# A change to a kernel

A Trainium2 kernel in Tile for eight cores. Each change is traced through the code before it is run; then its result is given, and at the end why.

## The inputs

From the reference program:

~~~python
kernel_name = 'mk_adaln_d1_jaxref_r8_2598e1'
~~~

The reference program's inputs, by name, type and shape, before any split over the cores:

~~~text
L0_attn_x: bfloat16 [16, 256, 256]
L0_attn_w0: bfloat16 [2, 128, 128]
L0_attn_w1: bfloat16 [2, 128, 128]
L0_attn_w2: bfloat16 [2, 128, 128]
L0_attn_W_qkv: bfloat16 [256, 768]
L0_attn_W_lr: bfloat16 [256, 6]
L0_attn_b_lr: bfloat16 [6]
L0_attn_W_proj: bfloat16 [256, 256]
L0_attn_onorm_w: bfloat16 [128]
L0_ffn_gate_w: bfloat16 [64, 256]
L0_ffn_w_gate: bfloat16 [64, 176, 256]
L0_ffn_w_up: bfloat16 [64, 176, 256]
L0_ffn_w_down: bfloat16 [64, 256, 176]
L0_ffn_sh_gate: bfloat16 [352, 256]
L0_ffn_sh_up: bfloat16 [352, 256]
L0_ffn_sh_down: bfloat16 [256, 352]
L0_c: bfloat16 [16, 256]
L0_wmod: bfloat16 [256, 1536]
~~~

## The kernel

This version passes the check below. Parts that the changes do not touch are left out, as marked.

~~~python
import concourse.bass as bass
from concourse import mybir
from concourse.libnrt import PhysicalAddress, get_dma_mask_from_physical, logical_to_physical_core_id
F32 = mybir.dt.float32
BF = mybir.dt.bfloat16
I32 = mybir.dt.int32
CUT = 32
NOV = 128 - CUT
ALU = mybir.AluOpType
ACT = mybir.ActivationFunctionType
AX = mybir.AxisListType
GROUPS = [list(range(8))]
NSA, NSB, NSC = 3.4375, -4.78125, 2.03125
# ... lines 14 to 19 left out
    def tile(self, t, tag, bufs):
        h = self.slots.setdefault(tag, [])
        if len(h) >= bufs:
            self.prev[t.tensor.name] = h[-bufs]
        h.append(t.tensor.name)
# ... lines 25 to 72 left out
def kernel(tc, ins, outs):
    nc = tc.nc
    V, S, G, T, Y = nc.vector, nc.scalar, nc.gpsimd, nc.tensor, nc.sync
    out = outs[0]
    pid = nc.vector.partition_id()
    pidy = nc.sync.partition_id()
    from contextlib import ExitStack
    ctx = ExitStack()
    C = ctx.enter_context(tc.sbuf_pool(name="const", bufs=1))
    def ct(shape, dt, name):
        return C.tile(shape, dt, name=name, tag=name)
    xt = ct([128, 4, 256], BF, "xt")
    cT = ct([128, 2, 2], BF, "cT")
    EV = ctx.enter_context(tc.sbuf_pool(name="every", bufs=2))
    wmod = EV.tile([128, 2, 1536], BF, name="wmod", tag="ev", bufs=2)
    actx = ExitStack()
    W = actx.enter_context(tc.sbuf_pool(name="stage", bufs=1))
    def at(shape, dt, name, bufs=1):
# ... lines 91 to 94 left out
    wn = {w: ct([128, 2, 128], BF, f"w{w}n") for w in range(3)}
    wp = ct([128, 2, 256], BF, "wp")
    onw = ct([128, 1], BF, "onw")
    gwn = ct([64, 256], BF, "gwn")
# ... lines 99 to 101 left out
    S.dma_start(out=cT[:, :, 0], in_=ins["L0_c"][0].rearrange("(k p) -> p k", p=128), allow_slow_non_contiguous=True)
    S.dma_start(out=wmod[:, :, 0:512], in_=wmv[:, :, 0:512])
    Y.dma_start(out=xt[0:64], in_=ins["L0_attn_x"][0].rearrange("(i c) d -> c i d", c=64))
    Y.dma_start(out=cT[:, :, 1], in_=ins["L0_c"][1].rearrange("(k p) -> p k", p=128), allow_slow_non_contiguous=True)
    Y.dma_start(out=xt[64:128], in_=ins["L0_attn_x"][1].rearrange("(i c) d -> c i d", c=64))
# ... lines 107 to 109 left out
    for w in (0, 2, 1):
        Y.dma_start(out=wn[w][:], in_=ins[f"L0_attn_w{w}"][:, :, :].rearrange("h p m -> p h m"))
    def late_loads():
        Y.dma_start(out=wmod[:, :, 512:1536], in_=wmv[:, :, 512:1536])
        Y.dma_start(out=wp[:], in_=ins["L0_attn_W_proj"][:, :].rearrange("(h p) m -> p h m", p=128))
        Y.dma_start(out=onw[:], in_=ins["L0_attn_onorm_w"][:].unsqueeze(1), allow_slow_non_contiguous=True)
        Y.dma_start(out=gwn[:], in_=ins["L0_ffn_gate_w"][:, :])
        for j, src in enumerate(("L0_ffn_sh_gate", "L0_ffn_sh_up")):
            Y.dma_start(out=shn[:, j, 0:2], in_=ins[src][0:256, :].rearrange("(r p) d -> p r d", p=128))
# ... lines 119 to 124 stand in the diff
        if fn is mm or fn == T.transpose:
            return ("PE", (a[0], [a[1], a[2]]), "mm"), (fn, a), k
        name = fn.__name__
        ins = [k[q] for q in ("in_", "in0", "in1", "in_to_replace", "in_values", "scale", "scalar", "scalar1") if q in k and hasattr(k[q], "tensor")]
        out = k["out"] if "out" in k else a[0]
        if k.get("op") is ALU.pow:
            name = "pow"
        if name == "scalar_tensor_tensor":
            name = "stt"
        return (ENG[id(fn.__self__)], (out, ins), name), (fn, a), k
# ... lines 135 to 137 left out
    def run(g):
        for op in g:
            if callable(op):
                op()
            elif op is not None:
                issue(op)
    def merge(streams):
        live = [[g, pen, None, al] for g, pen, al in streams]
        while live:
            call = None
            with tc.manual_schedule(engines=set(TYP.values())):
                while live and call is None:
                    best = None
                    for st_ in list(live):
                        if st_[2] is None:
                            try:
                                st_[2] = next(st_[0])
                            except StopIteration:
                                live.remove(st_)
                                continue
                        if isinstance(st_[2], float):
                            st_[1], st_[2] = st_[2], None
                            again = True
                            continue
                        if st_[2] is None:
                            continue
                        if callable(st_[2]):
                            key = -1.0
                        else:
                            t0_, t1_ = MG.look(st_[2])
                            key = t0_ + st_[1] + (st_[3] * (t1_ - t0_) if len(st_) > 3 else 0.0)
                        if best is None or key < best[0]:
                            best = (key, st_)
                    if best is None:
                        continue
                    op, best[1][2] = best[1][2], None
                    if callable(op):
                        call = op
                    else:
                        MG.put(op)
                        issue(op)
            if call is not None:
                call()
# ... lines 181 to 184 left out
    idb = ct([128, 128], BF, "idb")
    G.memset(idb[:], 0.0)
    G.affine_select(out=idb[:], in_=idb[:], compare_op=ALU.not_equal, fill=1.0, base=0, pattern=[[-1, 128]], channel_multiplier=1)
# ... lines 188 to 194 left out
    aI = ct([128, 384], BF, "aI")
    bI = ct([128, 128], BF, "bI")
    iota = ct([128, 32], BF, "iota")
    ltab = ct([128, 8, 8], F32, "ltab")
    def consts2():
        G.memset(bdo[:], 0.0)
# ... lines 201 to 209 stand in the diff
        G.memset(mBL[:], 0.0)
        G.memset(mBL[0:64, 64:128], 1.0)
        G.tensor_tensor(out=mLE[:], in0=bdo[:], in1=mBL[:], op=ALU.add)
        G.iota(out=iota[:], pattern=[[1, 32]], base=0, channel_multiplier=0, allow_small_or_imprecise_dtypes=True)
        G.memset(ltab[:], 0.0)
        for r in range(1, 8):
            G.memset(ltab[:, r, 0:r], 1.0)
    modb = ct([128, 6, 256], F32, "modb")
    qkvT, qkn, LL, Kst = {}, {}, {}, {}
    lr = ct([128, 4, 2, 3], F32, "lr")
# ... lines 220 to 225 left out
    K = actx.enter_context(tc.sbuf_pool(name="work", bufs=1))
    def wt(shape, dt, name, bufs=1):
        t = K.tile(shape, dt, name=name, tag=name, bufs=bufs)
        MG.tile(t[:], name, bufs)
        return t
    pctx = ExitStack()
    PS = pctx.enter_context(tc.psum_pool(name="psA", bufs=1))
    def pp(shape, dt, name, tag, bufs=1):
        t = PS.tile(shape, dt, name=name, tag=tag, bufs=bufs)
        MG.tile(t[:], "ps" + tag, bufs)
        return t
    def pG(name, h):
        return pp([128, 3, 128], F32, name, f"G{h}", 2)
    def pS(shape, dt, name):
        return pp(shape, dt, name, "S")
    def pO_(shape, dt, name):
        return pp(shape, dt, name, "O")
    def pC(shape, dt, name, h=0):
# ... lines 244 to 270 stand in the diff
        for j in (2, 5):
            yield OP(V.tensor_scalar, out=sgn[:], in0=modb[:, j], scalar1=0.0, scalar2=2.0, op0=ALU.is_ge, op1=ALU.mult)
            yield OP(V.scalar_tensor_tensor, out=modb[:, j], in0=modb[:, j], scalar=-1.0, in1=modb[:, j], op0=ALU.mult, op1=ALU.max)
            yield OP(V.tensor_scalar, out=modb[:, j], in0=modb[:, j], scalar1=0.25, scalar2=None, op0=ALU.max)
            yield OP(V.scalar_tensor_tensor, out=modb[:, j], in0=sgn[:], scalar=-1.0, in1=modb[:, j], op0=ALU.add, op1=ALU.mult)
    def layernorm(src, sh, sc, out_ap, tag, lo=None, E=None):
        st = wt([128, 6], F32, "st", 2)
        yield OP(V.bn_stats, out=st[:], in_=src)
        mv = wt([128, 2], F32, "mv", 2)
        yield OP(V.bn_aggr, out=mv[:], in_=st[:])
        ve = wt([128, 1], F32, "ve", 2)
        yield OP(V.tensor_scalar, out=ve[:], in0=mv[:, 1:2], scalar1=1e-5, scalar2=None, op0=ALU.add)
        rs = wt([128, 1], F32, "rs", 2)
        yield OP(G.tensor_tensor, out=rs[:], in0=ve[:], in1=mhalf[:, 0:1], op=ALU.pow)
        z = wt([128, 256], F32, "z", 2)
        yield OP(V.tensor_scalar, out=z[:], in0=src, scalar1=mv[:, 0:1], scalar2=rs[:, 0:1], op0=ALU.subtract, op1=ALU.mult)
        if lo is None:
            yield OP(V.tensor_tensor, out=z[:], in0=z[:], in1=modb[:, sc], op=ALU.mult)
            yield OP(V.tensor_tensor, out=out_ap, in0=z[:], in1=modb[:, sh], op=ALU.add)
        else:
            yield OP(E.tensor_tensor, out=z[:], in0=z[:], in1=modb[:, sc], op=ALU.mult)
            yield OP(E.tensor_tensor, out=z[:], in0=z[:], in1=modb[:, sh], op=ALU.add)
# ... lines 293 to 306 stand in the diff
    bv = blr[:].rearrange("p (i h) -> p h i", h=2)
    for k in range(2):
        S.copy(out=wl2[:, k, :, 0:2], in_=wv[:, k, :, 0:3:2])
        S.copy(out=wl2[:, k, :, 2:3], in_=wv[:, k, :, 1:2])
# ... lines 311 to 342 stand in the diff
    def stageB(ci):
        qkvT[ci] = at([128, 6, 128], BF, "qkvT", 4)
        qkn[ci] = at([128, 6, 128], BF, "qkn", 2)
        LL[ci] = at([128, 2, 3, 128], BF, "LL", 2)
        Kst[ci] = Kbuf[ci % 2]
        sg = wt([128, 6, 128], F32, "sgq")
        qk = qkn[ci]
        for a, b in ((0, 4), (4, 6)):
            pq = pS([128, b - a, 128], F32, f"pq{a}")
# ... lines 352 to 360 stand in the diff
        yield OP(V.tensor_scalar, out=n[:], in0=n[:], scalar1=1e-5, scalar2=None, op0=ALU.add)
        yield OP(V.reciprocal, out=n[:], in_=n[:])
        yield OP(V.tensor_tensor, out=qk[:, 0:4], in0=sg[:, 0:4], in1=n[:].unsqueeze(2).to_broadcast([128, 4, 128]), op=ALU.mult)
        pt = pS([128, 6, 128], BF, "pt6")
# ... lines 365 to 370 stand in the diff
        for b in range(2):
            sl = slice(64 * b, 64 * b + 64)
            yield OP(S.copy, out=Kst[ci][sl, :, 0:2, sl], in_=pg[sl, 0:2, sl].unsqueeze(2).to_broadcast([64, 2, 2, 64]))
            yield OP(S.copy, out=Kst[ci][sl, :, 2, sl], in_=pg[sl, 2:4, sl])
    def stageB2(ci):
        for h in range(2):
            dg = wt([128, 3, 128], BF, "dg")
            yield OP(G.tensor_tensor, out=dg[:], in0=idb[:].unsqueeze(1).to_broadcast([128, 3, 128]),
                            in1=lr[:, ci, h].unsqueeze(2).to_broadcast([128, 3, 128]), op=ALU.mult)
            pll = pS([128, 3, 128], F32, "pll")
# ... lines 381 to 394 stand in the diff
        yield OP(V.tensor_tensor, out=sq[:], in0=Rt[:], in1=Rt[:], op=ALU.mult)
        pn = pC([128, 4], F32, "pn", h)
        for i in range(2):
            for b in range(2):
                yield OP(mm, pn[:, 2 * i + b:2 * i + b + 1], sq[:, b, i, :], ones[:, 0:1])
        n6 = wt([128, 6], F32, f"nn6{h}")
        yield OP(V.reduce_sum, out=n6[:, 4:6], in_=sq[:, :, 2], axis=AX.X)
# ... lines 402 to 406 left out
        yield OP(G.tensor_tensor, out=n6b[:], in0=n6[:], in1=half[:, 0:6], op=ALU.pow)
        return n6b
    w0n = ct([128, 2, 6], F32, "w0n")
    iw0n = ct([128, 2, 6], F32, "iw0n")
    def norms0(h):
# ... lines 412 to 419 stand in the diff
        if sc is None:
            yield OP(S.copy, out=dst, in_=src)
        else:
            yield OP(S.activation, out=dst, in_=src, func=ACT.Copy, scale=sc)
    def gate(h, ci, R):
        pg = pG("pg", h)
        for i in range(2):
            for b in range(2):
                yield OP(mm, pg[:, i, 64 * b:64 * b + 64], R[:, b, i], qkvT[ci][:, 2 + h, 64 * b:64 * b + 64])
        return pg
    def step(ci, h, R, sig, pg):
        vT = qkvT[ci][:, 4 + h]
        if sig is not None:
            vs = wt([128, 128], BF, f"vTs{h}")
            yield OP(V.tensor_tensor, out=vs[:].rearrange("p (b c) -> p b c", b=2), in0=vT.rearrange("p (b c) -> p b c", b=2),
                     in1=sig["s"][:, 4:6].unsqueeze(2).to_broadcast([128, 2, 64]), op=ALU.mult)
            vT = vs[:]
        for b in range(2):
            yield OP(mm, pg[:, 2, 64 * b:64 * b + 64], R[:, b, 2], vT[:, 64 * b:64 * b + 64])
        s = wt([128, 128], BF, f"s{h}")
        gh = wt([128, 2, 128], BF, f"gh{h}")
        if sig is None:
            yield OP(S.activation, out=s[:], in_=pg[:, 0], func=ACT.Sigmoid)
            yield OP(V.tensor_copy, out=gh[:], in_=pg[:, 0:2])
        else:
            for b in range(2):
                yield OP(S.activation, out=s[:, 64 * b:64 * b + 64], in_=pg[:, 0, 64 * b:64 * b + 64], func=ACT.Sigmoid, scale=sig["s"][:, b:b + 1])
            yield OP(V.tensor_tensor, out=gh[:].rearrange("p i (b c) -> p (i b) c", b=2), in0=pg[:, 0:2].rearrange("p i (b c) -> p (i b) c", b=2),
                     in1=sig["s"][:, 0:4].unsqueeze(2).to_broadcast([128, 4, 64]), op=ALU.mult)
        dhh = wt([128, 128], BF, f"dhh{h}")
        yield OP(V.tensor_tensor, out=dhh[:], in0=pg[:, 2], in1=gh[:, 1], op=ALU.mult)
        sgm = wt([128, 128], BF, f"sgm{h}")
        yield OP(V.tensor_tensor, out=sgm[:], in0=gh[:, 0], in1=s[:], op=ALU.mult)
        T3 = wt([128, 3, 128], BF, f"T3{h}")
        u = wt([128, 128], BF, f"u{h}")
        yield OP(V.scalar_tensor_tensor, out=u[:], in0=s[:], scalar=-1.0, in1=sgm[:], op0=ALU.add, op1=ALU.mult)
        yield OP(V.tensor_tensor, out=T3[:, 1], in0=pg[:, 2], in1=sgm[:], op=ALU.mult)
        yield OP(V.tensor_tensor, out=u[:], in0=s[:], in1=u[:], op=ALU.subtract)
        yield OP(V.tensor_tensor, out=T3[:, 2], in0=sgm[:], in1=gh[:, 1], op=ALU.mult)
        yield OP(V.tensor_tensor, out=T3[:, 0], in0=dhh[:], in1=u[:], op=ALU.mult)
        if sig is None:
            Ts = T3
        else:
            Ts = wt([128, 2, 128], BF, f"T3s{h}")
            yield OP(G.tensor_tensor, out=Ts[:].rearrange("p i (b c) -> p (i b) c", b=2), in0=T3[:, 0:2].rearrange("p i (b c) -> p (i b) c", b=2),
                     in1=sig["inv"][:, 0:4].unsqueeze(2).to_broadcast([128, 4, 64]), op=ALU.mult)
# ... lines 466 to 471 stand in the diff
        yield OP(V.tensor_tensor, out=pr[:], in0=Kd[:], in1=Kst[ci][:, h], op=ALU.mult)
        ptr = pC([128, 8], F32, "ptr", h)
        for j in range(3):
            yield OP(mm, ptr[:, j:j + 1], pr[:, j], ones[:, 0:1])
        tr = wt([128, 3], F32, f"tr{h}")
        yield OP(V.tensor_copy, out=tr[:], in_=ptr[:, 0:3])
# ... lines 478 to 484 left out
        yield OP(V.tensor_scalar, out=n3[:], in0=ptr[:, 4:7], scalar1=0.0, scalar2=None, op0=ALU.max)
        n3b = wt([128, 3], F32, f"n3b{h}")
        yield OP(G.tensor_tensor, out=n3b[:], in0=n3[:], in1=half[:, 0:3], op=ALU.pow)
# ... lines 488 to 490 left out
        pN = pC([128, 3, 128], BF, "pN", h)
        for j in (2, 0, 1):
            yield OP(T.transpose, pN[:, j], (T3 if j == 2 else Ts)[:, j], idb[:])
        dn = wt([128, 3, 128], BF, f"dn{h}")
        yield OP(V.tensor_scalar, out=n3b[:], in0=n3b[:], scalar1=1e-7, scalar2=None, op0=ALU.add)
        inv = wt([128, 3], F32, f"inv{h}")
        yield OP(V.reciprocal, out=inv[:], in_=n3b[:])
        i2 = wt([128, 3], F32, f"i2{h}")
        yield OP(V.tensor_tensor, out=i2[:], in0=inv[:], in1=inv[:], op=ALU.mult)
        MT = wt([128, 3, 128], BF, f"MT{h}")
        cM = wt([128, 3, 128], BF, f"cM{h}")
        yield OP(V.scalar_tensor_tensor, out=cM[:], in0=pM[:], scalar=NSC, in1=i2[:].unsqueeze(2).to_broadcast([128, 3, 128]), op0=ALU.mult, op1=ALU.mult)
        for j in range(3):
            yield OP(S.activation, out=MT[:, j], in_=pMT[:, j], func=ACT.Copy, scale=i2[:, j:j + 1])
        for j in range(3):
            yield OP(S.activation, out=dn[:, j], in_=pN[:, j], func=ACT.Copy, scale=lr[:, ci, h, j:j + 1])
        pP = pG("pP", h)
        yield OP(mm, flat(pP[:]), idb[:], aI[:, 0:384], start=True, stop=False)
        for j in range(3):
            yield OP(mm, pP[:, j], MT[:, j], bI[:], start=False, stop=False)
            yield OP(mm, pP[:, j], MT[:, j], cM[:, j], start=False, stop=True)
        Pm = wt([128, 3, 128], BF, f"Pm{h}")
        yield from cp(Pm[:], pP[:])
        if sig is not None:
            R1s = wt([128, 2, 128], BF, f"R1s{h}")
            yield OP(G.tensor_tensor, out=R1s[:], in0=R[:, :, 2], in1=sig["s"][:, 4:6].unsqueeze(2).to_broadcast([128, 2, 128]), op=ALU.mult)
            sig["sq"] = wt([128, 4], F32, f"sqs{h}", bufs=2)
            yield OP(G.tensor_tensor, out=sig["sq"][:], in0=sig["s"][:, 0:4], in1=sig["s"][:, 0:4], op=ALU.mult)
# ... lines 519 to 525 left out
        yield from cp(L1[:], pL[:])
# ... lines 527 to 530 left out
        yield from cp(NT[:], pNT[:], NSC)
# ... lines 532 to 537 left out
        yield from vfill(pW, bI[:])
# ... lines 539 to 541 left out
        yield from cp(W1[:], pW[:], 1.0 / NSC)
        pTV = pG("pTV", h)
        yield from vfill(pTV, aI[:, 0:128])
# ... lines 545 to 548 left out
        yield OP(V.tensor_tensor, out=PU[:], in0=pPU[:], in1=inv[:].unsqueeze(2).to_broadcast([128, 3, 128]), op=ALU.mult)
# ... lines 550 to 552 left out
        yield from cp(TV[:], pTV[:])
        Rn = wt([128, 2, 3, 128], BF, f"R{h}", bufs=3)
        for b in range(2):
            pX = pG("pX", h)
            yield OP(mm, flat(pX[:, 0:2]), idb[:], flat(R[:, b, 0:2]), start=True, stop=False)
            yield OP(mm, pX[:, 2], idb[:], R[:, b, 2] if sig is None else R1s[:, b], start=False, stop=False)
# ... lines 559 to 562 left out
            if b == 0:
                yield OP(S.copy, out=Rn[:, b], in_=pX[:])
# ... lines 565 to 567 left out
        if ci < 3 and ("B", ci + 1) in flags:
            pgn = yield from gate(h, ci + 1, Rn)
        n6 = yield from norms(h, Rn, None if sig is None else sig["sq"][:])
        isn = wt([128, 6], F32, f"invs{h}", bufs=2)
        yield OP(V.scalar_tensor_tensor, out=isn[:], in0=n6[:], scalar=1e-5, in1=iw0n[:, h] if sig is None else sig["iw0s"][:], op0=ALU.add, op1=ALU.mult)
        sn = wt([128, 6], F32, f"sig{h}", bufs=4)
        yield OP(V.reciprocal, out=sn[:], in_=isn[:])
        nw = {"s": sn, "inv": isn}
        states[ci, h] = (Rn, nw)
        flags.add(("X", ci, h))
        if ci < 3:
            while ("B", ci + 1) not in flags:
                yield None
            if pgn is None:
                pgn = yield from gate(h, ci + 1, Rn)
# ... lines 583 to 589 left out
    def onehot(E, q, ci):
        return OP(E.tensor_tensor, out=Sgs[q][:, ci], in0=posm[:, ci, 8 * q:8 * q + 8].unsqueeze(2).to_broadcast([128, 8, 32]),
                  in1=iota[:].unsqueeze(1).to_broadcast([128, 8, 32]), op=ALU.is_equal)
    def counts():
        pc = pS([128, 320], F32, "pc")
        for cj in range(4):
            yield OP(mm, pc[:, 0:64], ones[:], sel[:, cj], start=(cj == 0), stop=(cj == 3))
        yield OP(V.tensor_copy, out=cnt[:], in_=pc[:, 0:64])
        for cj in range(4):
            yield OP(mm, pc[0:1, 64 + 64 * cj:128 + 64 * cj], ones[:, 0:1], sel[:, cj])
        states["pc"] = pc
    def opath(ci, R, sig):
# ... lines 602 to 605 left out
        po = pO_([128, 2, 2, 128], F32, "po")
        for h in range(2):
            for i in range(2):
                for b in range(2):
                    yield OP(mm, po[:, h, i, 64 * b:64 * b + 64], R[h][:, b, i], qkvT[ci][:, h, 64 * b:64 * b + 64])
        for h in range(2):
            yield OP(V.tensor_tensor, out=gh[:, h].rearrange("p i (b c) -> p (i b) c", b=2), in0=po[:, h].rearrange("p i (b c) -> p (i b) c", b=2),
                            in1=sig[h]["s"][:, 0:4].unsqueeze(2).to_broadcast([128, 4, 64]), op=ALU.mult)
        yield OP(S.activation, out=s[:], in_=gh[:, :, 0], func=ACT.Sigmoid)
        if ci == 3:
            flags.add("s3")
        yield OP(V.tensor_tensor, out=sT[:], in0=gh[:, :, 0], in1=gh[:, :, 1], op=ALU.mult)
        yield OP(V.tensor_tensor, out=sT[:], in0=sT[:], in1=s[:], op=ALU.mult)
        pw = pO_([128, 2, 2, 128], BF, "pw1")
        for b in range(2):
            for h in range(2):
                yield OP(T.transpose, pw[:, h, b], R[h][:, b, 2], idb[:])
        w1 = wt([128, 2, 2, 128], BF, "w1nat")
        yield OP(S.copy, out=w1[:], in_=pw[:])
        po2 = pO_([128, 2, 128], F32, "po2")
# ... lines 626 to 629 left out
        for h in range(2):
            yield OP(V.tensor_tensor, out=oT[:, h].rearrange("p (b c) -> p b c", b=2), in0=po2[:, h].rearrange("p (b c) -> p b c", b=2),
                            in1=sig[h]["s"][:, 4:6].unsqueeze(2).to_broadcast([128, 2, 64]), op=ALU.mult)
        osq = wt([128, 2, 128], BF, "osq")
        yield OP(V.tensor_tensor, out=osq[:], in0=oT[:], in1=oT[:], op=ALU.mult)
        pms = pO_([128, 2], F32, "pms")
        for h in range(2):
            yield OP(mm, pms[:, h:h + 1], osq[:, h], ones[:, 0:1])
        rs = wt([128, 2], F32, "ors", 2)
        yield OP(V.tensor_scalar, out=rs[:], in0=pms[:], scalar1=1.0 / 128, scalar2=1e-5, op0=ALU.mult, op1=ALU.add)
        yield OP(G.tensor_tensor, out=rs[:], in0=rs[:], in1=mhalf[:, 0:2], op=ALU.pow)
        pa = pO_([128, 2, 256], F32, "pa")
        for h in range(2):
            yield OP(mm, pa[:, h], oT[:, h], wp[:, h, :])
        t0 = wt([128, 256], F32, "t0")
        yield OP(S.activation, out=t0[:], in_=pa[:, 0], func=ACT.Copy, scale=rs[:, 0:1])
        yield OP(V.scalar_tensor_tensor, out=t0[:], in0=pa[:, 1], scalar=rs[:, 1:2], in1=t0[:], op0=ALU.mult, op1=ALU.add)
        yield OP(E.tensor_tensor, out=t0[:], in0=t0[:], in1=modb[:, 2], op=ALU.mult)
        yield OP(E.tensor_tensor, out=x1[:, ci], in0=t0[:], in1=xt[:, ci], op=ALU.add)
        lo = wt([128, 256], BF, "h2lo")
        yield from layernorm(x1[:, ci], 3, 4, h2[:, ci], "l2", lo=lo[:], E=E)
        pt = pO_([128, 4, 128], BF, "pt4")
        for k in range(2):
            yield OP(T.transpose, pt[:, k], h2[:, ci, 128 * k:128 * k + 128], idb[:])
            yield OP(T.transpose, pt[:, 2 + k], lo[:, 128 * k:128 * k + 128], idb[:])
        yield OP(V.tensor_copy, out=h2T[:, :, 128 * ci:128 * ci + 128], in_=pt[:, 0:2])
        loT = wt([128, 2, 128], BF, "loT")
        yield OP(S.copy, out=loT[:], in_=pt[:, 2:4])
        pl = pO_([128, 64], F32, "plg")
        for k in range(2):
            yield OP(mm, pl[:], h2T[:, k, 128 * ci:128 * ci + 128], gwT[:, k, :], start=(k == 0), stop=False)
        for k in range(2):
            yield OP(mm, pl[:], loT[:, k, :], gwT[:, k, :], start=False, stop=(k == 1))
        yield OP(V.tensor_copy, out=lg[:, ci], in_=pl[:])
        yield OP(V.max, out=mx[:, ci], in_=lg[:, ci])
        if ci == 3:
            flags.add("lg3")
        m6 = wt([128, 8], F32, "m6", 2)
        yield OP(V.tensor_copy, out=m6[:, 0:6], in_=mx[:, ci, 0:6])
        yield OP(V.tensor_copy, out=m6[:, 6:7], in_=mx[:, ci, 0:1])
        yield OP(V.tensor_copy, out=m6[:, 7:8], in_=mx[:, ci, 0:1])
        rep = wt([128, 64], F32, "rep")
        yield OP(V.match_replace, out=rep[:], in_to_replace=m6[:], in_values=lg[:, ci], imm_value=-3.0e38)
        yield OP(V.tensor_tensor, out=sel[:, ci], in0=rep[:], in1=lg[:, ci], op=ALU.not_equal)
        ppo = pO_([128, 64], F32, "pp")
        yield OP(mm, ppo[:], mLT[:], sel[:, ci])
        posf = wt([128, 64], F32, "posf")
        if ci == 3:
            yield from counts()
# ... lines 679 to 688 stand in the diff
    wl = {}
    def load_pair(p):
        wgn = at([128, 2, 256], BF, "wgn", 2)
        wun = at([128, 2, 256], BF, "wun", 2)
        wgt = at([48, 2, 256], BF, "wgt", 2)
        wut = at([48, 2, 256], BF, "wut", 2)
        wdn = at([128, 2, 2, 176], BF, "wdn", 2)
        es = bass.ds(pidy * 8 + 2 * p, 2)
# ... lines 697 to 702 left out
    def prep_pair(p, pp_):
# ... lines 704 to 709 left out
        for i in range(2):
# ... lines 711 to 713 left out
            for k in range(2):
                ks = slice(128 * k, 128 * k + 128)
                b0 = 352 * k
                yield OP(T.transpose, pe[:, b0:b0 + 128], wgn[:, e, ks], idb[:])
                yield OP(T.transpose, pe[:, b0 + 128:b0 + 256], wun[:, e, ks], idb[:])
                t0, t1 = (wgt, wut) if i == 0 else (wut, wgt)
                yield OP(T.transpose, pe[:, b0 + 256:b0 + 304], t0[:, e, ks], idb[0:48, 0:48])
                yield OP(T.transpose, pe[:, b0 + 304:b0 + 352], t1[:, e, ks], idb[0:48, 0:48])
                yield OP(T.transpose, pe[:, 704 + 128 * k:832 + 128 * k], wdn[:, k, e, 0:128], idb[:])
            cpy = S.copy
# ... lines 724 to 727 left out
            for k in range(2):
                yield OP(T.transpose, pdt[64 * i:64 * i + 48, 128 * k:128 * k + 128], wdn[:, k, e, 128:176], idb[:])
            yield OP(S.copy, out=stg[64 * i:64 * i + 48, DT:DT + 256], in_=pdt[64 * i:64 * i + 48, :])
        stgs[p] = stg
    stgs = {}
    def bcast(p, pool, tag, bufs):
        every[p] = pool.tile([128, 8, SW], BF, name=f"every{p}", tag=tag, bufs=bufs)
        with tc.collective(replica_groups=GROUPS, shared_outs=[every[p][:]], sems=1) as cc:
            (recv,) = cc.sems
            inc = cc.remote_dma_broadcast_einops(every[p][:], stgs[p][:], remote_sem=recv, repeat="R p f -> S p R f")
            cc.wait_inc(recv, inc, acquire=[every[p][:]])
    def prep_shared():
        for j in range(2):
            pe = pS([128, 704], BF, "psh")
            for k in range(2):
                for r in range(3):
                    n = 128 if r < 2 else 96
                    yield OP(T.transpose, pe[:, 352 * k + 128 * r:352 * k + 128 * r + n], shn[0:n, j, r, 128 * k:128 * k + 128], idb[0:n, 0:n])
            yield OP(V.tensor_copy, out=shT[:, j].rearrange("p a b -> p (a b)"), in_=pe[:])
        pe = pS([128, 3, 256], BF, "pshd")
        for r in range(3):
            n = 128 if r < 2 else 96
            for k in range(2):
                yield OP(T.transpose, pe[0:n, r, 128 * k:128 * k + 128], shdn[:, k, 128 * r:128 * r + n], idb[:])
        yield OP(V.tensor_copy, out=shdT[:, 0:2], in_=pe[:, 0:2])
# ... lines 753 to 770 stand in the diff
        yield 0.24
        yield from prep_pair(0, pO_)
        yield lambda: (load_pair(2), bcast(0, EV, "ev", 2))
        for ci in range(4):
            while ("X", ci, 0) not in flags or ("X", ci, 1) not in flags:
                yield None
            yield 0.039
            yield from opath(ci, [states[ci, 0][0], states[ci, 1][0]], [states[ci, 0][1], states[ci, 1][1]])
            flags.add(("O", ci))
            if ci < 3:
                for q in range(2):
                    yield onehot(V, q, ci)
            yield 0.24
            if ci == 0:
                yield from prep_pair(1, pO_)
                yield lambda: (load_pair(3), bcast(1, EV, "ev", 2))
    def exps(cis):
        for ci in cis:
# ... lines 789 to 794 stand in the diff
            yield 0.1
            yield from stageB(ci)
            yield from stageB2(ci)
            flags.add(("B", ci))
        yield 0.24
        yield from prep_shared()
        yield from prep_pair(2, pS)
        while ("X", 3, 1) not in flags:
            yield None
        yield from prep_pair(3, pS)
        while ("O", 2) not in flags or "s3" not in flags:
            yield None
        yield from exps(range(3))
        while "lg3" not in flags:
            yield None
        yield from exps([3])
# ... lines 811 to 822 stand in the diff
        inc = cc.remote_dma_broadcast_einops(call[:], cnt[:], remote_sem=recv, repeat="R p f -> S p R f")
        cc.wait_inc(recv, inc, acquire=[call[:]])
    for q in range(2):
        issue(onehot(V, q, 3))
    gp = pO_([128, 4, 64], F32, "gp")
    for ci in range(4):
# ... lines 829 to 834 stand in the diff
    MP = ctx.enter_context(tc.sbuf_pool(name="moe", bufs=1, reuse_waits="tile"))
    def mt(shape, dt, name):
        return MP.tile(shape, dt, name=name, tag=name)
    def mw(shape, dt, name, bufs=2):
        return MP.tile(shape, dt, name=name, tag=name, bufs=bufs)
    bcast(2, MP, "ev2", 1)
# ... lines 841 to 844 left out
    def pB(shape, dt, name):
        return PM.tile(shape, dt, name=name, tag="B", bufs=6)
# ... lines 847 to 850 left out
    st = {}
    def softmax():
        G.tensor_tensor(out=ex[:], in0=ex[:], in1=sel[:], op=ALU.mult)
        V.reduce_sum(out=sm[:], in_=ex[:], axis=AX.X)
        V.scalar_tensor_tensor(out=sm[:], in0=Z[:], scalar=1e-20, in1=sm[:], op0=ALU.mult, op1=ALU.add)
        V.reciprocal(out=sm[:], in_=sm[:])
    def capacity():
        t8 = mt([128, 8, 64], F32, "t8")
        G.tensor_tensor(out=t8[:], in0=call[:], in1=lrow[:].unsqueeze(2).to_broadcast([128, 8, 64]), op=ALU.mult)
        V.reduce_sum(out=base[:], in_=t8[:].rearrange("p r e -> p e r"), axis=AX.X)
    def capacity2():
        G.tensor_tensor(out=gpos[:], in0=gpos[:], in1=base[:].unsqueeze(1).to_broadcast([128, 4, 64]), op=ALU.add)
        V.scalar_tensor_tensor(out=ex[:], in0=gpos[:], scalar=768.0, in1=ex[:], op0=ALU.is_lt, op1=ALU.mult)
        for ci in range(4):
# ... lines 865 to 873 left out
        S.activation(out=sl[0:n], in_=ps[0][0:n], func=ACT.Silu)
        V.tensor_tensor(out=hsT[0:n, r], in0=ps[1][0:n], in1=sl[0:n], op=ALU.mult)
    def shared_down():
        for ci in range(4):
# ... lines 878 to 881 left out
    def moeA(gp_):
        if gp_ < 2:
            Sg = Sgs[gp_]
        else:
            Sg = C.tile([128, 4, 8, 32], BF, name="Sg", tag="Sg", bufs=2)
            V.tensor_tensor(out=Sg[:], in0=posm[:, :, 8 * gp_:8 * gp_ + 8].unsqueeze(3).to_broadcast([128, 4, 8, 32]),
                            in1=iota[:].unsqueeze(1).unsqueeze(1).to_broadcast([128, 4, 8, 32]), op=ALU.is_equal)
        xg = mw([128, 2, 4, 256], BF, "xg", 2)
        for hf in range(2):
            for c2 in range(2):
# ... lines 892 to 895 left out
                (S.copy if hf == 0 or (gp_ < 2 and c2 == 1) else V.tensor_copy)(out=xg[:, hf, 2 * c2:2 * c2 + 2], in_=px[:])
        for g in (2 * gp_, 2 * gp_ + 1):
            st[g] = dict(xg=xg, Sg=Sg, o=128 * (g % 2))
    def moeT(g):
        d = st[g]
        o = 4 * (g % 2)
        Sw = mw([128, 4, 4, 32], BF, "Sw", 2)
        G.tensor_tensor(out=Sw[:], in0=d["Sg"][:, :, o:o + 4, :], in1=wq[:, :, 4 * g:4 * g + 4].unsqueeze(3).to_broadcast([128, 4, 4, 32]), op=ALU.mult)
        ST = mw([128, 4, 128], BF, "ST", 4)
        ps = pB([128, 4, 128], BF, "pst")
        for ci in range(4):
            T.transpose(ps[:, ci], Sw[:, ci].rearrange("t e s -> t (e s)"), idb[:])
        V.tensor_copy(out=ST[:], in_=ps[:])
# ... lines 909 to 912 left out
    def moeB(g):
        d = st[g]
# ... lines 915 to 923 left out
        S.activation(out=sg0[:], in_=pg0[:], func=ACT.Silu)
        hT0 = mw([128, 4, 128], BF, "hT0", 4)
        V.tensor_tensor(out=hT0[:], in0=pu0[:], in1=sg0[:], op=ALU.mult)
# ... lines 927 to 934 left out
    def downs(g, ci, o):
        d = st[g]
# ... lines 937 to 942 left out
    def combine(g, ci, Og):
        mm(yy[ci // 2][:, ci % 2], st[g]["ST"][:, ci, :], Og, start=False, stop=(g == 15))
    def moeC(g):
        Og = mw([128, 4, 256], BF, "Og", 2)
        for c2 in range(2):
# ... lines 948 to 950 left out
            (S.copy if c2 == 0 else V.tensor_copy)(out=Og[:, 2 * c2:2 * c2 + 2], in_=pO[:])
        for ci in range(4):
            combine(g, ci, Og[:, ci, :])
    with tc.manual_schedule(engines=set(TYP.values())):
# ... lines 955 to 966 left out
    def overflow():
# ... lines 968 to 971 left out
        for ci in range(4):
            mm(pcn[:, ci], ones[:, 0:1], sel[:, ci])
        S.copy(out=cnt4, in_=pcn[:])
        V.reduce_max(out=key, in_=cnt4.rearrange("o c e -> o e c"), axis=AX.X)
        V.tensor_scalar(out=nov, in0=key, scalar1=CUT + 0.5, scalar2=None, op0=ALU.is_ge)
        V.reduce_sum(out=nof, in_=nov, axis=AX.X)
        noi = mt([1, 1], I32, "noi")
        V.tensor_copy(out=noi[:], in_=nof)
        G.iota(out=io, pattern=[[1, 128]], base=0, channel_multiplier=0, allow_small_or_imprecise_dtypes=True)
        V.scalar_tensor_tensor(out=key, in0=key, scalar=64.0, in1=io[0:1, 0:64], op0=ALU.mult, op1=ALU.add)
# ... lines 982 to 985 left out
        V.tensor_copy(out=ids[:], in_=srt)
        V.tensor_scalar(out=ids[:], in0=ids[:], scalar1=63, scalar2=None, op0=ALU.bitwise_and)
        xt8 = mt([128, 2, 4, 64], F32, "t8")
        posn, wqn = xt8[:, 0], xt8[:, 1]
        for ci in range(4):
            V.tensor_scalar(out=nat_in(posn[:, ci]), in0=perm_out(posm[:, ci]), scalar1=-CUT, scalar2=None, op0=ALU.add)
            V.tensor_copy(out=nat_in(wqn[:, ci]), in_=perm_out(wq[:, ci]))
        n = nc.values_load(noi[0:1, 0:1], min_val=0, max_val=64)
        with tc.For_i(0, n, 1) as i:
            e = nc.values_load(ids[0:1, bass.ds(i, 1)], engines=[mybir.EngineType.SP, mybir.EngineType.DVE], min_val=0, max_val=63)
            one_expert(e, posn, wqn, io)
    def one_expert(e, posn, wqn, io):
# ... lines 998 to 1002 left out
        for j, src in enumerate(("L0_ffn_w_gate", "L0_ffn_w_up")):
            Y.dma_start(out=raw[:, j, 0], in_=ins[src][bass.ds(e, 1), 0:128, :].rearrange("e f d -> f (e d)"))
            Y.dma_start(out=raw[0:48, j, 1], in_=ins[src][bass.ds(e, 1), 128:176, :].rearrange("e f d -> f (e d)"))
        for h in range(2):
            Y.dma_start(out=rawd[:, h], in_=ins["L0_ffn_w_down"][bass.ds(e, 1), 128 * h:128 * h + 128, :].rearrange("e p f -> p (e f)"))
        pe = pB([128, 2, 352], BF, "xpe")
        for k in range(2):
            for j in range(2):
                T.transpose(pe[:, k, 128 * j:128 * j + 128], raw[:, j, 0, 128 * k:128 * k + 128], idb[:])
                T.transpose(pe[:, k, 256 + 48 * j:304 + 48 * j], raw[0:48, j, 1, 128 * k:128 * k + 128], idb[0:48, 0:48])
        wT = xb[:, 0:704].rearrange("p (a b) -> p a b", a=2)
        S.copy(out=wT, in_=pe[:])
        pd = pB([128, 2, 256], BF, "xpd")
        for h in range(2):
            T.transpose(pd[:, 0, 128 * h:128 * h + 128], rawd[:, h, 0:128], idb[:])
            T.transpose(pd[0:48, 1, 128 * h:128 * h + 128], rawd[:, h, 128:176], idb[:])
        wd = xa[:, 1376:1888].rearrange("p (a b) -> p a b", a=2)
        S.copy(out=wd[:, 0], in_=pd[:, 0])
        S.copy(out=wd[0:48, 1], in_=pd[0:48, 1])
        Se = mt([128, 2, 4, NOV], BF, "xSe")
        V.tensor_tensor(out=Se[:, 0], in0=posn[:, :, bass.ds(e, 1)].to_broadcast([128, 4, NOV]),
                        in1=io[:, 0:NOV].unsqueeze(1).to_broadcast([128, 4, NOV]), op=ALU.is_equal)
        V.tensor_tensor(out=Se[:, 1], in0=Se[:, 0], in1=wqn[:, :, bass.ds(e, 1)].to_broadcast([128, 4, NOV]), op=ALU.mult)
        xe = xb[:, 704:704 + 8 * NOV].rearrange("p (a b c) -> p a b c", a=2, b=4)
        for hf in range(2):
# ... lines 1028 to 1030 left out
            S.copy(out=xe[:, hf], in_=px[:])
# ... lines 1032 to 1042 left out
        for ci in range(4):
            T.transpose(pst[0:NOV, ci], Se[:, 1, ci], idb[:])
        S.copy(out=STe[0:NOV], in_=pst[0:NOV])
        for ci in range(4):
# ... lines 1047 to 1049 left out
            S.copy(out=Oe[0:NOV, ci], in_=po[0:NOV])
# ... lines 1051 to 1069 left out
        V.tensor_tensor(out=tmp[:], in0=yy[ci // 2][:, ci % 2], in1=modb[:, 5], op=ALU.mult)
        V.tensor_tensor(out=fin[:, ci], in0=tmp[:], in1=x1[:, ci], op=ALU.add)
    last = range(12, 16)
    for ci in range(4):
# ... lines 1074 to 1088 left out
    with tc.collective(replica_groups=GROUPS, shared_outs=[fall[:]], sems=4) as cc:
        for arm in tc.SwitchCoreId([TYP["Pool"], TYP["Activation"], mybir.EngineType.SP], n=128):
            rank = arm.logical % 8
            first = logical_to_physical_core_id(arm.logical - rank)
            if rank:
                pa = PhysicalAddress.from_phys(first)
                mask = get_dma_mask_from_physical(arm.pa.phys, first)
                for ci in range(4):
                    cc.remote_dma(fall[:, ci, rank - 1], fin[:, ci], remote_sem=cc.sems[ci], pid=pa.pnc, routing_id=pa.rid, dma_engine_mask=mask)
# ... lines 1098 to 1108 left out
~~~

## The check

Each version is built for the chip and then run in the instruction-level simulator with its race detector on. The run must end, and the outputs must be finite and agree with the reference within bounds. A version can fail by a data race, a semaphore race, a deadlock, NaN or inf, wrong values, a read of memory that it has not written, or a refusal by the build. The simulator fills memory that was never written with NaN and refuses most reads of bytes that still belong to an earlier tile. Tile gives a tile its slot at its first write; tiles of one tag take their slots in the order in which the code first writes them, while other ready work may be reordered; a deadlock over slots is found when the kernel is built.

## Change 1, to the kernel above

~~~diff
--- before.py
+++ after.py
@@ -119,6 +119,9 @@
             Y.dma_start(out=shn[0:96, j, 2], in_=ins[src][256:352, :])
         Y.dma_start(out=shdn[:], in_=ins["L0_ffn_sh_down"][:, :].rearrange("(h p) f -> p h f", p=128))
     MG = Merge()
+    flags = set()
+    states = {}
+    warm = ct([128, 1], F32, "warm")
     ENG = {id(V): "DVE", id(S): "Activation", id(G): "Pool", id(T): "PE"}
     TYP = {"DVE": mybir.EngineType.DVE, "Activation": mybir.EngineType.Activation, "Pool": mybir.EngineType.Pool, "PE": mybir.EngineType.PE}
     def OP(fn, *a, **k):
@@ -201,9 +204,6 @@
         G.memset(bdo[0:64, 0:64], 1.0)
         G.memset(bdo[64:128, 64:128], 1.0)
         G.tensor_copy(out=bdof[:], in_=bdo[:])
-        for j in range(3):
-            V.tensor_scalar(out=aI[:, j * 128:j * 128 + 128], in0=idb[:], scalar1=NSA, scalar2=None, op0=ALU.mult)
-        V.tensor_scalar(out=bI[:], in0=idb[:], scalar1=NSB, scalar2=None, op0=ALU.mult)
     def consts3():
         G.memset(mLT[:], 1.0)
         G.affine_select(out=mLT[:], in_=mLT[:], compare_op=ALU.is_gt, fill=0.0, base=0, pattern=[[1, 128]], channel_multiplier=-1)
@@ -244,27 +244,12 @@
         return pp(shape, dt, name, f"C{h}")
     def mm(o, l, r, start=True, stop=True):
         T.matmul(o, l, r, start=start, stop=stop, skip_group_check=True)
-    with tc.high_priority(40000):
-        cs = ct([128, 2, 2], F32, "cs")
-        S.activation(out=cs[:], in_=cT[:], func=ACT.Sigmoid)
-        cf = ct([128, 2, 2], F32, "cf")
-        V.tensor_tensor(out=cf[:], in0=cs[:], in1=cT[:], op=ALU.mult)
-        chl = [ct([128, 2, 2], BF, "chi"), ct([128, 2, 2], BF, "clo")]
-        V.tensor_copy(out=chl[0][:], in_=cf[:])
-        V.tensor_tensor(out=chl[1][:], in0=cf[:], in1=chl[0][:], op=ALU.subtract)
-        csb = K.tile([128, 2, 2, 128], BF, name="csb", tag="csb", bufs=1)
-        for q in range(2):
-            for b in range(2):
-                V.tensor_copy(out=csb[:, q, :, 64 * b:64 * b + 64], in_=chl[q][:, :, b:b + 1].to_broadcast([128, 2, 64]))
     def modmm(j):
-        pm = (pS if j == 0 else pO_)([128, 512], F32, "pm")
+        pm = pO_([128, 512], F32, "pm")
         for q in range(2):
             for k in range(2):
                 yield OP(mm, pm[:], csb[:, q, k, :], wmod[:, k, 512 * j:512 * j + 512], start=(q + k == 0), stop=(q + k == 2))
         yield OP(S.copy, out=modb[:, 2 * j:2 * j + 2, :].rearrange("p a b -> p (a b)"), in_=pm[:])
-    with tc.high_priority(40000):
-        run(modmm(0))
-        V.tensor_scalar(out=modb[:, 1], in0=modb[:, 1], scalar1=1.0, scalar2=None, op0=ALU.add)
     def modclamp():
         yield OP(V.tensor_scalar, out=modb[:, 4], in0=modb[:, 4], scalar1=1.0, scalar2=None, op0=ALU.add)
         sgn = wt([128, 256], F32, "t0")
@@ -293,14 +278,10 @@
             yield OP(S.copy, out=out_ap, in_=z[:])
             yield OP(E.tensor_tensor, out=lo, in0=z[:], in1=out_ap, op=ALU.subtract)
     R = [wt([128, 2, 3, 128], BF, f"R{h}", bufs=3) for h in range(2)]
-    pw = pS([128, 2, 128], BF, "pw")
-    for h in range(2):
-        T.transpose(pw[:, h], wn[1][:, h, :], idb[:])
     for h in range(2):
         for b in range(2):
             S.copy(out=R[h][:, b, 0], in_=wn[0][:, h])
             S.copy(out=R[h][:, b, 1], in_=wn[2][:, h])
-            V.tensor_copy(out=R[h][:, b, 2], in_=pw[:, h])
     wl2 = ct([128, 2, 2, 3], BF, "wl2")
     bl2 = ct([128, 2, 3], F32, "bl2")
     wv = wlr[:].rearrange("p k (i h) -> p k h i", h=2)
@@ -311,32 +292,75 @@
     G.tensor_scalar(out=bl2[:, :, 0:2], in0=bv[:, :, 0:3:2], scalar1=LR0, scalar2=None, op0=ALU.add)
     G.tensor_scalar(out=bl2[:, :, 2:3], in0=bv[:, :, 1:2], scalar1=LR0, scalar2=None, op0=ALU.add)
     h1T = at([128, 2, 512], BF, "h1T")
-    def stageA():
-        st = K.tile([128, 4, 6], F32, name="st4", tag="st4", bufs=1)
-        mv = K.tile([128, 4, 2], F32, name="mv4", tag="mv4", bufs=1)
+    rs = wt([128, 4], F32, "rs4")
+    mv = K.tile([128, 4, 2], F32, name="mv4", tag="mv4", bufs=1)
+    pl4 = pO_([128, 4, 6], F32, "pl")
+    def tileA(ci):
+        z = wt([128, 256], F32, "z", 2)
+        yield OP(V.scalar_tensor_tensor, out=z[:], in0=xt[:, ci], scalar=mv[:, ci, 0:1], in1=modb[:, 1], op0=ALU.subtract, op1=ALU.mult)
+        h1 = wt([128, 256], BF, "h1", 2)
+        yield OP(V.scalar_tensor_tensor, out=h1[:], in0=z[:], scalar=rs[:, ci:ci + 1], in1=modb[:, 0], op0=ALU.mult, op1=ALU.add)
+        pt = pC([128, 2, 128], BF, "pt")
+        for k in range(2):
+            yield OP(T.transpose, pt[:, k], h1[:, 128 * k:128 * k + 128], idb[:])
+        yield OP(S.copy, out=h1T[:, :, 128 * ci:128 * ci + 128], in_=pt[:])
+        for k in range(2):
+            yield OP(mm, pl4[:, ci], h1T[:, k, 128 * ci:128 * ci + 128], wl2[:, k].rearrange("p h i -> p (h i)"), start=(k == 0), stop=(k == 1))
+    st = K.tile([128, 4, 6], F32, name="st4", tag="st4", bufs=1)
+    ve = wt([128, 4], F32, "ve4")
+    with tc.high_priority(40000), tc.manual_schedule(engines=set(TYP.values())):
+        cs = ct([128, 2, 2], F32, "cs")
+        S.activation(out=cs[:], in_=cT[:], func=ACT.Sigmoid)
+        cf = ct([128, 2, 2], F32, "cf")
+        V.tensor_tensor(out=cf[:], in0=cs[:], in1=cT[:], op=ALU.mult)
+        chl = [ct([128, 2, 2], BF, "chi"), ct([128, 2, 2], BF, "clo")]
+        V.tensor_copy(out=chl[0][:], in_=cf[:])
+        V.tensor_tensor(out=chl[1][:], in0=cf[:], in1=chl[0][:], op=ALU.subtract)
+        csb = K.tile([128, 2, 2, 128], BF, name="csb", tag="csb", bufs=1)
+        for q in range(2):
+            for b in range(2):
+                V.tensor_copy(out=csb[:, q, :, 64 * b:64 * b + 64], in_=chl[q][:, :, b:b + 1].to_broadcast([128, 2, 64]))
+        pm = pS([128, 512], F32, "pm")
+        for q in range(2):
+            for k in range(2):
+                mm(pm[:], csb[:, q, k, :], wmod[:, k, 0:512], start=(q + k == 0), stop=(q + k == 2))
         for ci in range(4):
             V.bn_stats(out=st[:, ci], in_=xt[:, ci])
         for ci in range(4):
             V.bn_aggr(out=mv[:, ci], in_=st[:, ci])
-        ve = wt([128, 4], F32, "ve4")
         V.tensor_scalar(out=ve[:], in0=mv[:, :, 1], scalar1=1e-5, scalar2=None, op0=ALU.add)
-        rs = wt([128, 4], F32, "rs4")
         G.tensor_tensor(out=rs[:], in0=ve[:], in1=mhalf[:, 0:4], op=ALU.pow)
-        pl = pO_([128, 4, 6], F32, "pl")
-        for ci in range(4):
-            z = wt([128, 256], F32, "z", 2)
-            V.scalar_tensor_tensor(out=z[:], in0=xt[:, ci], scalar=mv[:, ci, 0:1], in1=modb[:, 1], op0=ALU.subtract, op1=ALU.mult)
-            h1 = wt([128, 256], BF, "h1", 2)
-            V.scalar_tensor_tensor(out=h1[:], in0=z[:], scalar=rs[:, ci:ci + 1], in1=modb[:, 0], op0=ALU.mult, op1=ALU.add)
-            pt = pC([128, 2, 128], BF, "pt")
-            for k in range(2):
-                T.transpose(pt[:, k], h1[:, 128 * k:128 * k + 128], idb[:])
-            S.copy(out=h1T[:, :, 128 * ci:128 * ci + 128], in_=pt[:])
-            for k in range(2):
-                mm(pl[:, ci], h1T[:, k, 128 * ci:128 * ci + 128], wl2[:, k].rearrange("p h i -> p (h i)"), start=(k == 0), stop=(k == 1))
-        V.tensor_tensor(out=lr[:].rearrange("p c h i -> p c (h i)"), in0=pl[:], in1=bl2[:].rearrange("p h i -> p (h i)").unsqueeze(1).to_broadcast([128, 4, 6]), op=ALU.add)
+        S.copy(out=modb[:, 0], in_=pm[:, 0:256])
+        V.tensor_scalar(out=modb[:, 1], in0=pm[:, 256:512], scalar1=1.0, scalar2=None, op0=ALU.add)
+        run(tileA(0))
+        pw = pp([128, 2, 128], BF, "pw", "G0", 2)
+        for h in range(2):
+            T.transpose(pw[:, h], wn[1][:, h, :], idb[:])
+        for h in range(2):
+            for b in range(2):
+                V.tensor_copy(out=R[h][:, b, 2], in_=pw[:, h])
+        for j in range(3):
+            V.tensor_scalar(out=aI[:, j * 128:j * 128 + 128], in0=idb[:], scalar1=NSA, scalar2=None, op0=ALU.mult)
+        V.tensor_scalar(out=bI[:], in0=idb[:], scalar1=NSB, scalar2=None, op0=ALU.mult)
+    def pro():
+        for ci in range(1, 4):
+            yield from tileA(ci)
+        yield OP(V.tensor_tensor, out=lr[:].rearrange("p c h i -> p c (h i)"), in0=pl4[:], in1=bl2[:].rearrange("p h i -> p (h i)").unsqueeze(1).to_broadcast([128, 4, 6]), op=ALU.add)
+        while "sg" not in flags:
+            yield None
         lrf = lr[:].rearrange("p a b c -> p (a b c)")
-        S.activation(out=lrf, in_=lrf, func=ACT.Softplus)
+        yield OP(S.activation, out=lrf, in_=lrf, func=ACT.Softplus)
+        flags.add("sp")
+        yield OP(S.activation, out=warm[:], in_=cs[:, 0, 0:1], func=ACT.Sigmoid)
+        for h in range(2):
+            yield from norms0(h)
+            flags.add(("N", h))
+        pgw = pO_([128, 2, 64], BF, "pgw")
+        for k in range(2):
+            yield OP(T.transpose, pgw[:, k], gwn[:, 128 * k:128 * k + 128], idb[0:64, 0:64])
+        yield OP(V.tensor_copy, out=gwT[:], in_=pgw[:])
+        yield OP(V.tensor_scalar, out=wp[:], in0=wp[:], scalar1=onw[:, 0:1], scalar2=None, op0=ALU.mult)
+        flags.add("pl")
     Kbuf = [at([128, 2, 3, 128], BF, f"Kst{q}") for q in range(2)]
     for q in range(2):
         V.memset(Kbuf[q][:], 0.0)
@@ -352,9 +376,11 @@
             for k in range(2):
                 yield OP(mm, pq[:].rearrange("p a b -> p (a b)"), h1T[:, k, 128 * ci:128 * ci + 128], wqkv[:, k, 128 * a:128 * b], start=(k == 0), stop=(k == 1))
             yield OP(S.activation, out=sg[:, a:b], in_=pq[:], func=ACT.Sigmoid)
+            if ci == 0 and a:
+                flags.add("sg")
             yield OP(V.tensor_tensor, out=sg[:, 0:4] if a == 0 else qk[:, 4:6], in0=pq[:], in1=sg[:, a:b], op=ALU.mult)
         sq = wt([128, 4, 128], F32, "sqq")
-        yield OP(G.tensor_tensor, out=sq[:], in0=sg[:, 0:4], in1=sg[:, 0:4], op=ALU.mult)
+        yield OP((V if ci == 0 else G).tensor_tensor, out=sq[:], in0=sg[:, 0:4], in1=sg[:, 0:4], op=ALU.mult)
         n = wt([128, 4], F32, "qn", 2)
         yield OP(V.reduce_sum, out=n[:], in_=sq[:], axis=AX.X)
         yield OP(G.tensor_tensor, out=n[:], in0=n[:], in1=half[:, 0:4], op=ALU.pow)
@@ -365,6 +391,7 @@
         for j in range(6):
             yield OP(T.transpose, pt[:, j], qk[:, j], idb[:])
         yield OP(S.copy, out=qkvT[ci][:], in_=pt[:])
+        flags.add(("Q", ci))
         pg = pS([128, 4, 128], F32, "pgs")
         for j in range(4):
             yield OP(mm, pg[:, j], qkvT[ci][:, 2 + j], qkvT[ci][:, 2 + j])
@@ -381,14 +408,8 @@
             yield OP(mm, pll[:].rearrange("p a b -> p (a b)"), bdo[:], dg[:].rearrange("p a b -> p (a b)"))
             for j in range(3):
                 yield OP(S.activation, out=LL[ci][:, h, j], in_=pll[:, j], func=ACT.Copy, scale=lr[:, ci, h, j:j + 1])
-    with tc.high_priority(30000):
-        stageA()
-        run(stageB(0))
     consts2()
-    with tc.high_priority(25000):
-        run(stageB2(0))
     late_loads()
-    V.tensor_scalar(out=wp[:], in0=wp[:], scalar1=onw[:, 0:1], scalar2=None, op0=ALU.mult)
     consts3()
     def norms(h, Rt, scl):
         sq = wt([128, 2, 3, 128], BF, f"sqn{h}")
@@ -412,8 +433,6 @@
         n6 = yield from norms(h, R[h], None)
         yield OP(V.tensor_scalar, out=w0n[:, h], in0=n6[:], scalar1=1e-30, scalar2=None, op0=ALU.max)
         yield OP(V.reciprocal, out=iw0n[:, h], in_=w0n[:, h])
-    for h in range(2):
-        run(norms0(h))
     def flat(ap):
         return ap.rearrange("p a b -> p (a b)")
     def cp(dst, src, sc=None):
@@ -466,6 +485,8 @@
         pGr = pG("pGr", h)
         for j in (1, 2, 0):
             yield OP(mm, pGr[:, j], T3[:, j], T3[:, j])
+        while ("B", ci) not in flags or ("N", h) not in flags:
+            yield None
         Kd = wt([128, 3, 128], BF, f"Kd{h}")
         yield OP(V.tensor_tensor, out=Kd[:], in0=pGr[:], in1=LL[ci][:, h], op=ALU.mult)
         pr = wt([128, 3, 128], BF, f"pr{h}")
@@ -679,10 +700,6 @@
         yield OP(V.scalar_tensor_tensor, out=posf[:], in0=ppo[:], scalar=1.0, in1=sel[:, ci], op0=ALU.add, op1=ALU.mult)
         yield OP(V.tensor_scalar, out=perm_out(posm[:, ci]), in0=nat_in(posf[:]), scalar1=-1.0, scalar2=None, op0=ALU.add)
     gwT = ct([128, 2, 64], BF, "gwT")
-    pgw = pO_([128, 2, 64], BF, "pgw")
-    for k in range(2):
-        T.transpose(pgw[:, k], gwn[:, 128 * k:128 * k + 128], idb[0:64, 0:64])
-    V.tensor_copy(out=gwT[:], in_=pgw[:])
     every = {}
     shT = ct([128, 2, 2, 352], BF, "shT")
     shdT = ct([128, 3, 256], BF, "shdT")
@@ -753,18 +770,18 @@
         yield OP(V.tensor_copy, out=shdT[0:96, 2], in_=pe[0:96, 2])
     load_pair(0)
     load_pair(1)
-    flags = set()
-    states = {}
-    lrow = ct([128, 8], F32, "lrow")
-    V.tensor_copy(out=lrow[:], in_=ltab[:].rearrange("p a b -> p (a b)")[:, bass.ds(pid * 8, 8)])
     def chain(h):
         R_, sig = R[h], None
+        while ("Q", 0) not in flags:
+            yield None
         pg = yield from gate(h, 0, R_)
         for ci in range(4):
             while ci == 3 and ("O", 0) not in flags:
                 yield None
             R_, sig, pg = yield from step(ci, h, R_, sig, pg)
     def outs_():
+        while "pl" not in flags:
+            yield None
         yield from modmm(1)
         yield from modmm(2)
         yield from modclamp()
@@ -789,6 +806,12 @@
             yield OP(G.tensor_scalar, out=nmx[:, ci:ci + 1], in0=mx[:, ci, 0:1], scalar1=-1.0, scalar2=None, op0=ALU.mult)
             yield OP(S.activation, out=ex[:, ci], in_=lg[:, ci], func=ACT.Exp, bias=nmx[:, ci:ci + 1], accum_out=Z[:, ci:ci + 1])
     def feed():
+        yield 0.0
+        yield from stageB(0)
+        while "sp" not in flags:
+            yield None
+        yield from stageB2(0)
+        flags.add(("B", 0))
         for ci in range(1, 4):
             while ci > 1 and (("X", ci - 2, 0) not in flags or ("X", ci - 2, 1) not in flags):
                 yield None
@@ -811,12 +834,11 @@
         yield OP(S.activation, out=warm[:], in_=Z[:, 3:4], func=ACT.Silu)
     nmx, Z, sm = (ct([128, 4], F32, n) for n in ("nmx", "Z", "sm"))
     ex, gpos = (ct([128, 4, 64], F32, n) for n in ("ex", "gpos"))
-    warm = ct([128, 1], F32, "warm")
     cnt = ct([128, 64], F32, "cnt")
     cmi = ct([1, 1], I32, "cmi")
     Sgs = [C.tile([128, 4, 8, 32], BF, name=f"Sg{q}", tag="Sg", bufs=2) for q in range(2)]
     with tc.high_priority(20000):
-        merge([(chain(0), 0.0, 0.082), (chain(1), 0.0, 0.082), (outs_(), 0.3, -0.046), (feed(), 0.35, -0.089)])
+        merge([(pro(), 0.2, 0.0), (chain(0), 0.0, 0.082), (chain(1), 0.0, 0.082), (outs_(), 0.3, -0.046), (feed(), 0.35, -0.089)])
     call = ct([128, 8, 64], F32, "call")
     with tc.collective(replica_groups=GROUPS, shared_outs=[call[:]], sems=1) as cc:
         (recv,) = cc.sems
@@ -829,6 +851,8 @@
         for cj in range(4):
             mm(gp[:, ci], (mLT if cj == ci else mLE if cj < ci else mBL)[:], sel[:, cj], start=(cj == 0), stop=(cj == 3))
     V.tensor_copy(out=gpos[:], in_=gp[:])
+    lrow = ct([128, 8], F32, "lrow")
+    V.tensor_copy(out=lrow[:], in_=ltab[:].rearrange("p a b -> p (a b)")[:, bass.ds(pid * 8, 8)])
     V.reduce_max(out=cmi[:], in_=states["pc"][0:1, 64:320], axis=AX.X)
     pctx.close()
     actx.close()
~~~

### Trace

1. The diff, hunk by hunk.
   - `flags`, `states` and `warm` are created early.
   - The `aI`/`bI` writes leave `consts2`.
   - The `cs`…`csb` block and `modmm(0)` leave their place; `modmm` now always uses tag O.
   - The `pw` transposes leave tag S.
   - `stageA` becomes `tileA(ci)` (tags z, h1, C0; `pl4` on tag O), a manually scheduled prologue, and the generator `pro`.
   - `stageB` sets "sg" and ("Q",ci); its square for chunk 0 goes to VectorE.
   - The direct calls of `stageA`, `stageB(0)`, `stageB2(0)`, the `wp` scaling, `norms0` and the `gwT` build leave.
   - `step` waits on ("B",ci) and ("N",h); `chain` waits on ("Q",0); `outs_` waits on "pl".
   - `feed` runs chunk 0; `merge` gets a fifth stream.
   - `lrow` is written after `gpos`.

2. Flag cycle: can `merge` spin with every stream yielding None? `feed` starts with `yield 0.0`, which `isinstance(st_[2], float)` consumes, and then `stageB(0)` has no wait. It adds "sg" after the second Sigmoid (a=4, where `a` is true) and ("Q",0) after the `qkvT[0]` copy. `pro` runs tileA 1, 2, 3 without a wait, needs "sg", then adds "sp". `feed` then runs `stageB2(0)` and adds ("B",0). `pro` goes on to ("N",0), ("N",1) and "pl", waiting on nobody. The chains need Q, B and N; `outs_` needs "pl". For ci=1 `feed` has no X wait; for ci=2 it needs ("X",0,h), which follows B0, N and gate 1. No arrow returns to its origin, so the spin does not arise.

3. Does a reader get issued before the writer of its bytes? `h1T` columns 0:128 are written by `run(tileA(0))` in the prologue, before `merge`. Columns 128:512 come from `pro`; `stageB(1)` comes in `feed` only after "sp", and `flags.add("sp")` follows tileA(3). `lr` is read by `stageB2(0)` after "sp" and by `dn` in `step`, behind ("B",ci). `LL[ci]` and `Kst[ci]` are first read at `Kd` and `pr`, directly below the new wait. `iw0n` is read after ("N",h). `gwT` and the scaled `wp` are read in `opath`, behind "pl". Every moved read has its writer issued first, so dependency tracking orders it.

4. Remaining constants. `aI` and `bI` are written from `idb` in the prologue, and `idb` is filled earlier by `G.affine_select`. `bdo` is written by `consts2()`, still called before `merge`, and its reader `stageB2(0)` is now later than before. `Kbuf` is memset before `merge`. `mLT` and `mLE` come from `consts3()`, also before. `R[h][:, b, 2]` is written from `pw` in the prologue, ahead of both gates. No orphaned read appears.

5. Python names: `rs`, `mv` and `pl4` are closed over by lazily run generators. Is one rebound before `merge`? `layernorm` and `opath` have their own local `rs`. `st = {}` rebinds `st`, but after `merge`, and `tileA` does not use `st`. `gwT` is defined later than `pro` but before it runs. `modmm` has its own `pm`. Each lookup finds the intended tile in the printed lines.

6. Tag O has one slot. `pl4` is called before the prologue and first written by tileA(0). Its last reader is the `lr` addition in `pro`. The next O tile in code order of writes is `pgw`, in the same generator after that read. Then `outs_` starts only after "pl", with `modmm(1)`. Could `outs_` write O while `pl4` lives? The "pl" wait closes that. The four groups in `pl4` share a bank; each starts with `start=(k == 0)` and ends before the next. By the Trainium skill's PSUM page, the start clears written bits across the bank and not the data, so closed groups keep their sums.

7. Tag C0 has one slot. `pt` of tileA 0 comes in the prologue, then `pt` of tileA 1 to 3 and `pn` of `norms0(0)` come in one stream. `chain(0)` first takes C0 at `ptr`, below the ("N",0) wait. C1 has `norms0(1)` and then `chain(1)`, likewise. If the waits were absent, interleaved holders could block each other; here N follows the whole norm computation.

8. Tag G0 has two slots. `pw` takes one, `pg` of gate 0 the other, and `pGr` the third use, reusing the slot of `pw`, whose four VectorE copies are already issued in the prologue. `pg` may stay live meanwhile. G1 has only `pg` and `pGr` before the wait. Tag S: `pm` of the prologue is read by `S.copy` and `V.tensor_scalar`; afterwards `feed` takes `pq0`, `pq4`, `pt6`, `pgs`, `pll` in series. `counts` in chunk 3 is untouched. No slot waits for a reader issued later on a blocked queue.

9. SBUF tags: z and h1 have two slots. Uses are tileA(0), then 1, 2, 3 in `pro`, each read before the stream goes on; `layernorm` shares z only after "pl". `rs4`, `mv4`, `ve4` and `st4` have a single holder each. `sqn{h}` and `nn6{h}` pass from `norms0(h)` to the chain behind ("N",h).

10. PSUM collision: `S.copy(... pm[:, 0:256])` and VectorE's `pm[:, 256:512]` read one bank with two engines. The Trainium skill's PSUM page says even two reads collide there. Both are accesses of one tile, and Tile serializes two engines in one bank of a tensor. `pl4` written by TensorE and read by VectorE falls under the same tracking. Closed.

11. Legality: `(V if ci == 0 else G).tensor_tensor` has SBUF operands only. The GpSimd operation in the prologue reads `ve` and `mhalf`, both SBUF. VectorE's addition of `pl4` and `bl2` takes one PSUM input. `warm` reads `cs`, a constant tile still alive. The `OP` names used (stt, pow, activation, tensor_scalar, reciprocal) already pass through `merge`.

12. The prologue under `manual_schedule` fixes each engine's order. PE has the modulation matmuls, the tileA(0) transposes, its two matmuls, then `pw`. The matmuls need `wl2`, copied on ScalarE earlier in code and independent of the block; `mhalf` is among lines left out and set before by the earlier reader's need. Each instruction depends on something issued above it, so no inversion shows.

13. `lrow`: ltab is filled in `consts3`, VectorE writes `lrow` after `gpos`, and the only printed reader, `capacity`, comes later. The constant pool is still open, and the size is unchanged.

14. Weighing: no fault follows from the printed lines. The riskiest access is the long-lived `pl4` in the single O slot beside `outs_`, closed by `while "pl" not in flags`. The second is `h1T` in `stageB(1)`, closed by the "sp" wait. The forecast is a pass, with a remainder for the builder's handling of the manual block.

Verdict before the run: it passes the check (chance of passing: 80 in 100).

### Result

The version passed the check.

## Why change 1 passed

A near version read memory that it had not written, or went out of bounds:

~~~text
concourse.bass_interp.WorkerFailure: Worker process crashed during simulation: 1 (exit code 1), 2 (exit code 1), 3 (exit code 1), 4 (exit code 1), 5 (exit code 1), 6 (exit code 1), 7 (exit code 1), 8 (exit code 1)
Worker 1 raised RuntimeError: Attempt to read data for sbuf tensor aI_149 (id: 30) accessed memory that's uninitialized
(The other workers' errors are in this exception's `raised`, and on stderr.)
~~~

From that version to this one:

~~~diff
--- before.py
+++ after.py
@@ -340,4 +340,7 @@
             for b in range(2):
                 V.tensor_copy(out=R[h][:, b, 2], in_=pw[:, h])
+        for j in range(3):
+            V.tensor_scalar(out=aI[:, j * 128:j * 128 + 128], in0=idb[:], scalar1=NSA, scalar2=None, op0=ALU.mult)
+        V.tensor_scalar(out=bI[:], in0=idb[:], scalar1=NSB, scalar2=None, op0=ALU.mult)
     def pro():
         for ci in range(1, 4):
@@ -357,7 +360,4 @@
             yield OP(T.transpose, pgw[:, k], gwn[:, 128 * k:128 * k + 128], idb[0:64, 0:64])
         yield OP(V.tensor_copy, out=gwT[:], in_=pgw[:])
-        for j in range(3):
-            yield OP(V.tensor_scalar, out=aI[:, j * 128:j * 128 + 128], in0=idb[:], scalar1=NSA, scalar2=None, op0=ALU.mult)
-        yield OP(V.tensor_scalar, out=bI[:], in0=idb[:], scalar1=NSB, scalar2=None, op0=ALU.mult)
         yield OP(V.tensor_scalar, out=wp[:], in0=wp[:], scalar1=onw[:, 0:1], scalar2=None, op0=ALU.mult)
         flags.add("pl")
~~~

The change moves much of the setup, `stageB(0)` and `stageB2(0)` included, into generators that `merge` interleaves, so a tile's writer must be issued before any stream reaches its reader. The tightest case is `aI`. `step` reads it in `yield OP(mm, flat(pP[:]), idb[:], aI[:, 0:384], start=True, stop=False)`, and `bI` two lines on. The chain reaches those lines once ("Q",0), ("B",0) and ("N",h) are set; in the first step nothing before them waits for "pl".

The near version wrote `aI` and `bI` in `pro`, after `norms0` for both h and after the `gwT` copy, just before "pl". ("N",0) and ("N",1) were already set by then, so a chain could be issued past its wait and read `aI` ahead of the write. Its message names that tile: "sbuf tensor aI_149 (id: 30) accessed memory that's uninitialized". The message does not name the reader; the `pP` matmul is the likely one.

This version writes both in the manually scheduled prologue, in program order before `merge` starts, so every later read depends on them. The deciding rule, taken from code and message: Tile orders a read only after writes already issued. Of the other moved writers, those of `h1T`, `lr`, `LL`, `iw0n`, `gwT` and `wp` sit ahead of a flag that their readers in other streams wait for, or before `merge`.

On a chip. No chip run of this version is shown, and a pass in the simulator leaves that open.

The trace in hindsight. The forecast was right. Step 4 decided it: "`aI` and `bI` are written from `idb` in the prologue", before `merge`. Steps 2 and 3 close the flags and the other moved writers.

Step 2 errs in a detail: ("X",0,h) need not follow gate 1, since `flags.add(("X", ci, h))` stands before the wait for ("B",1) and the gate comes earlier only where ("B",1) is already set; its conclusion holds. Step 12 rests on left-out lines for `mhalf`, and its "set before by the earlier reader's need" is a guess. Step 14 ranks `pl4` as riskiest; the near version shows `aI` was at least as exposed, since no flag stands between its writer and the chain. The result settles for the simulator the doubts about the single slot of tag O, the C and G slots and the manual block.

To carry over. When straight-line setup is moved into generators that a scheduler interleaves, check for each tile that its write is issued before the streams start, or stands ahead of its reads in its own stream and ahead of a flag that every other reading stream waits for.
